# A change to a kernel

A Trainium2 kernel in raw Bass. Each change is traced through the code before it is run; then its result is given, and at the end why.

## The inputs

From the reference program:

~~~python
kernel_name = 'mk_gnn_ffn_d1_gnn_r8_481e9d'
~~~

The reference program's inputs, by name, type and shape:

~~~text
x: float32 [12500, 256]
src: int32 [200000]
dst: int32 [200000]
edge_weight: float32 [200000]
L0_gnn_W1: float32 [256, 256]
L0_gnn_b1: float32 [256]
L0_gnn_W2: float32 [256, 256]
L0_gnn_b2: float32 [256]
L0_ffn_W1: float32 [256, 1024]
L0_ffn_b1: float32 [1024]
L0_ffn_Wg: float32 [1024, 8]
L0_ffn_bg: float32 [8]
L0_ffn_Wd: float32 [8, 1024, 256]
L0_ffn_bd: float32 [8, 256]
~~~

## The kernel

This version passes the check below. Parts that the changes do not touch are left out, as marked.

~~~python
import concourse.bass as bass
from concourse import mybir
from contextlib import ExitStack
P = 128
def bass_gnn_then_routed_ffn(
    nc: bass.Bass,
    x: bass.AP,
    src: bass.AP,
    dst: bass.AP,
    edge_weight: bass.AP,
    gnn_W1: bass.AP,
    gnn_b1: bass.AP,
    gnn_W2: bass.AP,
    gnn_b2: bass.AP,
    ffn_W1: bass.AP,
    ffn_b1: bass.AP,
    ffn_Wg: bass.AP,
    ffn_bg: bass.AP,
    ffn_Wd: bass.AP,
    ffn_bd: bass.AP,
    out: bass.AP,
):
    f32, i32, i16 = mybir.dt.float32, mybir.dt.int32, mybir.dt.int16
    ALU, ACT, AX = mybir.AluOpType, mybir.ActivationFunctionType, mybir.AxisListType
    N, C = x.shape
    E = dst.shape[0]
    HID = ffn_W1.shape[1]
    NX = ffn_Wg.shape[1]
    KC = C // P
    KH = HID // P
    T = 4
    GE = T * P
    W = 96
    SLOTS = 8
    HALF = SLOTS // 2
    ITERS = -(-E // (GE * SLOTS))
    NG = ITERS * SLOTS
    NH = NG // HALF
    NB = -(-N // P)
    LAST = N - (NB - 1) * P
    NPAD = NB * P
    LEAD = 3
    DEPTH = 5
    AGG = NPAD + W
    LATE = DEPTH + 1
    NRING = 3
    HA = (NB - LATE) // 2
    CLEAR = AGG * 17 // 32
    GCH = -(-NG // P)
    AHEAD = 4
    TBL = NG + AHEAD * HALF
    FULL_ROWS = E // GE
    LAST_EDGES = E - FULL_ROWS * GE
    FIRST_GATHERS = [max(1, -(-(E - (NG - 1 - u) * GE) // P)) if E < (NG - u) * GE else T for u in range(HALF)]
    FEWER = [T - n for n in FIRST_GATHERS] + [0] * HALF
    BODY = (GCH - 1) * P
    TAILG = NG - BODY
    NT = NB + NX - 1
    QB = 4
    RING = 2 * QB
    LB = 7
    PAY = HID + C
    FAR = float(NT * P)
    PG = P + NX
    PERB = 512 // PG
    FUSED = 2 * PERB
    EPS = 1e-5
    PACK = 14
    KWIN = (N - 1) // W
    LNT = 7
    LNR = LNT * P
    LNC = NB // LNT
    RAWI = LNC // 2 + 1
    LNSHORT = LNC * LNR - N
    assert NH - 1 + LEAD >= NB and LATE + 2 * HA == NB
    assert SLOTS == 2 * HALF and HALF == 4 and NB < 256 and NPAD < (1 << PACK)
    assert NB % (2 * LB) == 0 and C + (KH - FUSED) * P <= 512 and 0 < TAILG <= 32 and FULL_ROWS > BODY
    assert NB == LNC * LNT and LNC == 2 * (RAWI - 1) and RAWI % 2 == 0 and LNC == 14 and NT % RING == 1 and NH < P
    assert ITERS % 2 == 1 and ITERS > RAWI + 2 and RAWI % 4 == 0 and E > (NG - SLOTS) * GE
    xn_d = nc.dram_tensor("xn_scratch", [N, C], f32, kind="Internal").ap()
    h1_d = nc.dram_tensor("h1_scratch", [NPAD, C], f32, kind="Internal").ap()
    gate_d = nc.dram_tensor("gate_scratch", [NB, P], f32, kind="Internal").ap()
    pay_d = nc.dram_tensor("pay_scratch", [NPAD, PAY], f32, kind="Internal").ap()
    ctx = ExitStack()
    with ctx:
        def sb(name, shape, dt=f32):
            return ctx.enter_context(nc.sbuf_tensor(name, shape, dt))
        def ps(name, shape):
            return ctx.enter_context(nc.psum_tensor(name, shape, f32))
        def sem(name):
            return ctx.enter_context(nc.semaphore(name))
        aggT = sb("aggT", [P, KC, AGG])
        rows = sb("rows", [P, SLOTS, T, C])
        tdst = sb("tdst", [P, T, TBL])
# ... lines 95 to 97 left out
        S = sb("S", [P, HALF, T, W])
# ... lines 99 to 102 left out
        wins = sb("wins", [1, NG, 2], i32)
        wg1 = sb("wg1", [P, KC, C])
        wg2 = sb("wg2", [P, KC, C])
        w1 = sb("w1", [P, KC, HID])
        identg = sb("identg", [P, KH, PG])
        b1col = sb("b1col", [P, KH])
        brow = sb("brow", [P, 2 * C + NX])
        zb = sb("zb", [P, C])
# ... lines 111 to 113 left out
        upto = sb("upto", [P, P])
        zeros = sb("zeros", [P, KC, P])
        stage = sb("stage", [P, KC, P])
        zneg = sb("zneg", [P, C])
        zexp = sb("zexp", [P, C])
        work = sb("work", [P, 16 * C])
        HT = work[:, 0:HID].rearrange("p (k n) -> p k n", k=KH)
        hid = work[:, HID:2 * HID].rearrange("p (k n) -> p k n", k=KH)
        payh = work[:, 2 * HID:3 * HID]
        w0 = 3 * HID
        xnT = work[:, w0:w0 + C].rearrange("p (k n) -> p k n", k=KC)
        xn2, x1, xb = (work[:, w0 + C * n:w0 + C * (n + 1)] for n in (1, 2, 3))
        hout = payh[:, 0:C]
# ... lines 127 to 132 left out
        LG = sb("LG", [P, NB + DEPTH + 1, NX])
        lgflat = LG[:, :, :].rearrange("p b e -> p (b e)")
        lg0 = 0
        def of_logits(*shape):
            nonlocal lg0
            n = 1
            for d in shape:
                n *= d
            lg0 += n
            assert lg0 <= (NB + DEPTH + 1) * NX
            return lgflat[:, lg0 - n:lg0]
# ... lines 144 to 159 left out
        RW = GCH * GE
        def table(n, dt=f32):
            v = flat[:, n * RW:(n + 1) * RW]
            return (v if dt is f32 else v.bitcast(dt)).rearrange("p (c e) -> p c e", c=GCH)
        rdst_i, rsrc_i, rwgt, rdst, rsrc, rrel = table(0, i32), table(1, i32), table(2), table(3), table(4), table(5)
        def gvec(n, dt=f32):
            v = flat[:, 6 * RW + n * GCH:6 * RW + (n + 1) * GCH]
            return v if dt is f32 else v.bitcast(dt)
        def grow(n, dt=f32):
            v = work[0:1, n * GCH * P:(n + 1) * GCH * P]
            return v if dt is f32 else v.bitcast(dt)
        rflat = rows[:, :, :, :].rearrange("p s t c -> p (s t c)")
        def gate(n):
            return rflat[:, n * NB * NX:(n + 1) * NB * NX].rearrange("p (b e) -> p b e", e=NX)
        def per_node(n):
            return rflat[:, 7 * NB * NX + n * NB:7 * NB * NX + (n + 1) * NB]
        wdk = flat[:, 0:NX * KH * C].rearrange("p (k xc) -> p k xc", k=KH)
        o1 = NX * KH * C
        bd = flat[:, o1:o1 + NX * C]
        o2 = o1 + NX * C
        obuf = flat[:, o2:o2 + QB * C].rearrange("p (b c) -> p b c", b=QB)
        payx = flat[:, o2 + QB * C:o2 + QB * C + QB * PAY].rearrange("p (b f) -> p b f", b=QB)
        o3 = o2 + QB * C
        lane_is = flat[:, o3:o3 + NRING * LB * P].rearrange("p (s b n) -> p s b n", s=NRING, b=LB)
        o4 = o3 + NRING * LB * P
        in_tile = [work[:, at:at + LB * NT].rearrange("p (b n) -> p b n", b=LB) for at in (0, LB * NT, 3 * HID)]
        tile_is = flat[:, o4:o4 + NRING * LB * NT].rearrange("p (s b n) -> p s b n", s=NRING, b=LB)
        HTx = work[:, 0:2 * HID].rearrange("p (b k n) -> p b k n", b=2, k=KH)
        assert KC == 2 and max(o3 + QB * PAY, o4 + NRING * LB * NT) <= KC * AGG and 6 * RW + 8 * GCH <= KC * AGG
        assert 8 * GCH * P <= 16 * C and 7 * NB * NX + 16 * NB <= SLOTS * T * C
        pA = ps("pA", [P, 2, 512])
        pZ = ps("pZ", [P, 512])
        pT = ps("pT", [P, 512])
        pB = ps("pB", [P, 1024])
        pC = ps("pC", [P, 1024])
        pOV = pZ[:, C:C + KC * W]
        pROW = (pC[0:1, 0:NG], pT[0:1, 0:NG])
        pL = pT[:, 0:NT]
        pG = pZ[0:NB, 0:P]
        pF = pC[:, :].rearrange("p (b n) -> p b n", b=2)[:, :, 0:PERB * PG].rearrange("p b (c g) -> p b c g", g=PG)
        pLG = pZ[:, C + KC * W:C + KC * W + NX]
        def group_sum(u):
            at = u % 2 * C
            return pA[:, u // 2, at:at + KC * W]
        block = ctx.enter_context(nc.Block())
        s_held = {e.engine: sem(f"held_{n}") for n, e in
                  (("sync", nc.sync), ("pool", nc.gpsimd), ("dve", nc.vector), ("act", nc.scalar))}
        s_const = sem("constants_ready")
        NCONST = 10 + sum(n > 0 for n in FEWER)
        s_rows_clear = sem("edge_rows_padded")
        s_rows = [sem(f"edge_rows_loaded_{n}") for n in ("src", "dst", "weight")]
        s_w = sem("weights_loaded")
        s_tchain = sem("dve_table_step")
        s_float = sem("edge_rows_float")
        s_rel = sem("edge_rows_relative")
        s_tT = sem("table_transposed")
        s_tcopied = sem("table_copied")
        s_gvec = sem("group_vectors_ready")
        s_grow = sem("group_rows_ready")
        s_regs = sem("register_table_ready")
        s_tbl_clear = sem("tables_cleared")
        s_st = sem("row_statistics_taken")
        s_var = sem("row_variance_ready")
        s_std = sem("row_std_ready")
        s_rstd = sem("row_rstd_ready")
        s_nmr = sem("row_scales_ready")
        s_na = sem("rows_normalised")
        s_xin = sem("x_chunk_loaded")
        s_xs = sem("x_chunk_statistics_taken")
        s_xvar = sem("x_chunk_variance_ready")
        s_xstd = sem("x_chunk_std_ready")
        s_xrstd = sem("x_chunk_rstd_ready")
        s_xnmr = sem("x_chunk_scales_ready")
# ... lines 233 to 247 left out
        s_zexp = [sem(f"Z_exp_ready_{l}") for l in range(2)]
        s_zb = [sem(f"Z_biased_{l}") for l in range(2)]
        s_zneg = [sem(f"Z_negative_part_{l}") for l in range(2)]
        s_elu = [sem(f"elu_ready_{l}") for l in range(2)]
# ... lines 252 to 264 left out
        s_gelu = sem("hidden_activated")
        s_log = sem("logits_ready")
        s_lgp = sem("logits_parts_ready")
        s_lg = sem("logits_copied")
# ... lines 269 to 299 left out
        def need(eng, semaphore, value):
            if isinstance(value, int) and value < 1:
                return
            eng.wait_ge(semaphore, value)
        def hold(eng, semaphore, value):
            if isinstance(value, int) and value < 1:
                return
            eng.wait_ge(semaphore, value)
            if not isinstance(value, int):
                eng.sem_inc(s_held[eng.engine], 1)
        class Steps:
            def __init__(self, eng, semaphore):
                self.eng, self.sem, self.base, self.n = eng, semaphore, 0, 0
            def then(self, ins, own=False):
                self.n += 1
                ins.then_inc(self.sem, 1)
                (hold if own else need)(self.eng, self.sem, self.base + self.n)
        def within(value, low, high):
            return nc.s_assert_within(value, low, high, skip_runtime_bounds_check_because=
                                      "windows end at the group's largest dst, which is below the number of nodes")
        def runs(eng, count):
            yield 0
            with eng.Fori(1, count - 1) as i:
                yield i
            yield count - 1
        def block_of(j):
            return bass.ds(j * -P + (NB - 1) * P, P)
        def flows(k, j):
            return not isinstance(j, int) or j - k < NB
        def half_flags(eng, layer, h):
            v = eng.value_load(regs[0:1, bass.ds(h, 1), 0 if layer else 3], min_val=0, max_val=(1 << 17) - 1)
            return v >> 16, (v >> 8) & 255, v & 255
        def overflow_windows(eng, g):
            ws = eng.value_load(wins[0:1, bass.ds(g, 1), 0], min_val=0, max_val=NG * P)
            we = eng.value_load(wins[0:1, bass.ds(g, 1), 1], min_val=0, max_val=NG * P)
            return ws, we
        def ticks(eng, start, end, tick):
            with eng.If(start < end):
                with eng.Fori(start, end) as j:
                    tick(nc.s_assert_within(j, 0, NB - 1, skip_runtime_bounds_check_because=
                                            "the table's last end is the number of blocks"))
        @block.sync
        def _(sp):
            tables = ((rsrc_i, src, s_rows[0]), (rdst_i, dst, s_rows[1]), (rwgt, edge_weight, s_rows[2]))
            def body(to, frm, done):
                sp.dma_start(to[:, 0:GCH - 1, :],
                             frm[0:BODY * GE].rearrange("(c p e) -> p c e", p=P, e=GE)).then_inc(done, 16)
            def tail(to, frm, done):
                sp.dma_start(to[0:FULL_ROWS - BODY, GCH - 1, :],
                             frm[BODY * GE:FULL_ROWS * GE].rearrange("(p e) -> p e", e=GE)).then_inc(done, 16)
                sp.dma_start(to[FULL_ROWS - BODY:FULL_ROWS - BODY + 1, GCH - 1, 0:LAST_EDGES],
                             frm[FULL_ROWS * GE:E].rearrange("(a e) -> a e", a=1)).then_inc(done, 16)
# ... lines 352 to 358 left out
            for to, frm in ((wg1, gnn_W1), (wg2, gnn_W2), (w1, ffn_W1),
                            (identg[:, :, P:PG], ffn_Wg)):
                sp.dma_start(to[:, :, :], frm.rearrange("(k p) n -> p k n", p=P)).then_inc(s_w, 16)
            for at, frm in ((0, gnn_b1), (C, gnn_b2), (2 * C, ffn_bg)):
# ... lines 363 to 378 left out
            def load_x(j):
                if isinstance(j, int) and j == 0:
                    sp.dma_start(xb[0:LAST, :], x[(NB - 1) * P:N, :]).then_inc(s_xb, 16)
                else:
                    sp.dma_start(xb, x[block_of(j), :]).then_inc(s_xb, 16)
# ... lines 384 to 398 left out
            for j in range(DEPTH):
                blocks_io(j, lambda: load_x(j), x1_rows=j > 0, hidden_rows=False)
            with sp.Fori(DEPTH, NB) as j:
                blocks_io(j, lambda: load_x(j))
            for j in range(NB, NB + DEPTH):
                blocks_io(j, x1_rows=j == NB)
            sp.wait_ge(s_stage[1], NB + 1)
            for k in range(KH):
                sp.dma_start(wdk[:, k, :].rearrange("p (x c) -> p x c", x=NX),
                             ffn_Wd[:, k * P:(k + 1) * P, :].rearrange("x p c -> p x c")).then_inc(s_wd, 16)
# ... lines 409 to 415 left out
        def _(pool):
# ... lines 417 to 438 left out
            def gathers(layer, source, h, quarter, first=False):
                half = quarter % 2
                for u in range(HALF):
                    s = half * HALF + u
                    if u == 0:
                        hold(pool, s_idx[layer], h + 1)
                    hold(pool, s_mm[layer], HALF * h + u + 1)
                    for t in range(FIRST_GATHERS[u] if first else T):
                        at = idx[:, quarter, u, t:t + 1]
                        pool.indirect_dma_start(rows[:, s, t, :], None, source,
                                                bass.IndirectOffsetOnAxis(at, 0))\
                            .then_inc(s_gath[layer][s], 16)
            def halves(layer, source, low, high):
                for h in range(low, high):
                    gathers(layer, source, h, h % 4)
            def rounds(layer, source, low, high):
                with pool.Fori(low // 4, high // 4) as r:
                    for n in range(4):
                        gathers(layer, source, 4 * r + (low % 4 + n), (low + n) % 4)
            RAWH = 2 * RAWI + 1
            LOOPS = (RAWH - 2) // 4 * 4 + 2
# ... lines 460 to 472 left out
            def gather(t, q, r):
                hold(pool, s_ids, t + 1)
                pool.indirect_dma_start(payx[:, q, :], None, pay_d,
                                        bass.IndirectOffsetOnAxis(ids[:, r:r + 1], 0)).then_inc(s_pg[q], 16)
            def gather_gates(t, q, r):
                pool.indirect_dma_start(gates[:, q:q + 1], None, gate_d.rearrange("b (p a) -> (b p) a", a=1),
                                        bass.IndirectOffsetOnAxis(ids[:, r:r + 1], 0)).then_inc(s_gg[q], 16)
            def scatter(t, q, r):
                hold(pool, s_o, t + 3)
                pool.indirect_dma_start(out, bass.IndirectOffsetOnAxis(ids[:, r:r + 1], 0), obuf[:, q, :],
                                        None, bounds_check=N - 1, oob_is_err=False).then_inc(s_out[q], 16)
# ... lines 484 to 499 left out
        def _(act):
            def copy_table(n):
                c = n % GCH
                cnt = P if c < GCH - 1 else TAILG
                act.wait_ge(s_tT, n + 1)
                at = NG - c * P - cnt
                act.activation((tsrc, twgt, tdst)[n // GCH][:, :, at:at + cnt],
                               pB[:, (n % 2) * 512:(n % 2 + 1) * 512].rearrange("p (t g) -> p t g", t=T)[:, :, 0:cnt],
                               ACT.Copy).then_inc(s_tcopied, 1)
# ... lines 509 to 517 left out
            def stage_block(layer, j, h):
                act.wait_ge(s_add[layer], HALF * h + HALF)
                hold(act, s_z[layer], j + 1)
                act.activation(stage[:, :, :], aggT[:, :, block_of(j)],
                               ACT.Copy).then_inc(s_stage[layer], 1)
            def exponent(layer, j):
                act.wait_ge(s_zb[layer], j + 2)
                act.wait_ge(s_elu[layer], j + 1)
                act.activation(zneg[:, :], zb[:, :], ACT.Relu, scale=-1.0).then_inc(s_zneg[layer], 1)
                act.wait_ge(s_zneg[layer], j + 1)
                act.activation(zexp[:, :], zneg[:, :], ACT.Exp, scale=-1.0).then_inc(s_zexp[layer], 1)
            def tick1(j, h):
                if flows(0, j):
                    stage_block(0, j, h)
                exponent(0, j)
                if flows(0, j):
                    hold(act, s_stage[0], j + 2)
                    act.activation(aggT[:, :, block_of(j)], zeros[:, :, :], ACT.Copy).then_inc(s_blkclear, 1)
            def tick2(j, h):
                if flows(0, j):
                    stage_block(1, j, h)
                if flows(1, j):
                    exponent(1, j)
                if flows(2, j):
                    act.wait_ge(s_var2, j + 1)
                    act.wait_ge(s_xn2, j + 1)
                    act.activation(bstd[:, 0:1], bmv[:, 1:2], ACT.Sqrt, bias=epsc[:, :]).then_inc(s_std2, 1)
                act.wait_ge(s_hback, j + 2)
                act.wait_ge(s_payfree, j + 1)
                act.activation(payh[:, 0:FUSED * P].rearrange("p (b c n) -> p b c n", b=2, n=P), pF[:, :, :, 0:P],
                               ACT.Copy)
                act.activation(payh[:, FUSED * P:], pT[:, C:C + (KH - FUSED) * P], ACT.Copy).then_inc(s_payc, 1)
                if flows(4, j):
                    act.wait_ge(s_hb, j + 2)
                    act.wait_ge(s_log, j + 2)
                    act.activation(HT, hid, ACT.Gelu).then_inc(s_gelu, 1)
            for sm in (s_stage[0], s_zexp[0], s_stage[1], s_zexp[1], s_std2, s_gelu, s_payc):
                act.sem_inc(sm, 1)
            def chunk_rows(c):
                at = c * LNR - ((c + 3) >> 4) * LNSHORT - ((c + 2) >> 4) * LNR
                return bass.ds(at if isinstance(c, int) else nc.s_assert_within(
                    at, 0, N - LNR, skip_runtime_bounds_check_because="the last chunk ends at the last row"), LNR)
            def load_chunk(c, buf):
                act.dma_start(xc[buf], x[chunk_rows(c), :].rearrange("(p t) f -> p t f", t=LNT)).then_inc(s_xin, 16)
            def row_root(pair, s):
                act.wait_ge(s_var, pair + 1)
                act.activation(std[:, s:s + 2, :], mv[:, s:s + 2, :, 1], ACT.Sqrt, bias=epsc[:, :]).then_inc(s_std, 1)
            def row_normalise(pair, s):
                act.wait_ge(s_nmr, pair + 1)
                for n in range(2):
                    for t in range(T):
                        last = act.activation(rows[:, s + n, t, :], rows[:, s + n, t, :], ACT.Identity,
                                              bias=nmr[:, s + n, t:t + 1], scale=rstd[:, s + n, t:t + 1])
                    last.then_inc(s_na, 1)
            def chunk_root(c):
                act.wait_ge(s_xvar, c + 1)
                act.activation(xstd[:, :], xmv[:, :, 1], ACT.Sqrt, bias=epsc[:, :]).then_inc(s_xstd, 1)
            def chunk_normalise(c, buf):
                act.wait_ge(s_xnmr, c + 1)
                for t in range(LNT):
                    last = act.activation(xc[buf][:, t, :], xc[buf][:, t, :], ACT.Identity,
                                          bias=xnmr[:, t:t + 1], scale=xrstd[:, t:t + 1])
                last.then_inc(s_xna, 1)
            def chunk_store(c, buf):
                hold(act, s_xna, c + 1)
                act.dma_start(xn_d[chunk_rows(c), :].rearrange("(p t) f -> p t f", t=LNT), xc[buf])\
                   .then_inc(s_xst, 16)
# ... lines 585 to 613 left out
            for layer in range(2):
                with act.Fori(0 if layer else RAWI, ITERS) as i:
                    for half in range(2):
                        h = 2 * i + half
                        _, start, end = half_flags(act, layer, h)
                        ticks(act, start, end, lambda j: (tick1, tick2)[layer](j, h))
                _, start, end = half_flags(act, layer, NH)
                ticks(act, start, end, lambda j: (tick1, tick2)[layer](j, NH))
                if layer == 0:
                    tick1(NB, None)
            act.wait_ge(s_dlog, 1)
            act.activation(gate(1)[:, LATE:, :], gate(0)[:, LATE:, :], ACT.Exp).then_inc(s_gexp, 1)
            for j in range(NB, NB + DEPTH):
                tick2(j, None)
                if j == NB + DEPTH - 2:
                    act.preload_act_table(ACT.Exp)
            act.wait_ge(s_dlog, 2)
            act.activation(gate(1)[:, 0:LATE, :], gate(0)[:, 0:LATE, :], ACT.Exp).then_inc(s_gexp, 1)
            NUM = per_node(12)
# ... lines 633 to 642 left out
            def copy_half(t, b2):
                act.wait_ge(s_eT, t + 1)
                act.wait_ge(s_y, t + 1)
                act.activation(HTx[:, b2, 0:KH // 2, :],
                               (pB, pC)[b2][:, 0:512].rearrange("p (k n) -> p k n", k=KH // 2),
                               ACT.Copy).then_inc(s_eTa, 1)
            with act.Fori(0, NT // 2) as i:
# ... lines 650 to 653 left out
        def _(dve):
# ... lines 655 to 658 left out
            def stage_idx(layer, h, at):
                to = idx[:, bass.ds(at, 1), :, :].rearrange("p a g t -> p (a g) t")
                v.tensor_copy(to, tsrc[:, :, bass.ds(h * HALF, HALF)].rearrange("p t g -> p g t"))\
                 .then_inc(s_idx[layer], 1)
            def tables():
# ... lines 664 to 670 left out
                LO, HI, D, Q = gvec(0), gvec(1), gvec(2), gvec(3)
# ... lines 672 to 695 left out
            dve.wait_ge(s_const, 4)
            v.tensor_copy(identg[:, :, 0:P], ident[:, :].unsqueeze(1).to_broadcast([P, KH, P])).then_inc(s_const, 1)
            dve.wait_ge(s_const, NCONST)
            dve.wait_ge(s_tcopied, 3 * GCH)
            dve.wait_ge(s_tbl_clear, 3)
            def build_S(layer, g, half):
                dve.wait_ge(s_mm[layer], g + (SLOTS - HALF + 1))
                for t in range(T):
                    last = v.tensor_scalar(S[:, half, t, :], iota_w[:, :], tdst[:, t, bass.ds(g, 1)],
                                           twgt[:, t, bass.ds(g, 1)], ALU.is_equal, ALU.mult)
                last.then_inc(s_S[layer], 1)
            def overflow(layer, g, base):
                ws, we = overflow_windows(dve, g)
                with dve.If(ws < we):
                    with dve.Fori(ws, we) as w:
# ... lines 711 to 720 left out
                        far = aggT[:, :, bass.ds(at, W)]
                        v.tensor_tensor(far, far, pOV.rearrange("p (k n) -> p k n", k=KC), ALU.add)\
                         .then_inc(s_ovadd[layer], 1)
                        hold(dve, s_ovadd[layer], w + 1)
            def bases_of(h, u):
                pair = dve.value_load(regs[0:1, bass.ds(h, 1), 1 + u // 2], min_val=0,
                                      max_val=(1 << 2 * PACK) - 1)
                return [nc.s_assert_within(one, 0, N - 1, skip_runtime_bounds_check_because=
                                           "a dst is below the number of nodes")
                        for one in (pair & ((1 << PACK) - 1), pair >> PACK)]
            def wide_groups(layer, h):
                hold(dve, s_add[layer], HALF * h + HALF)
                for u in range(0, HALF, 2):
                    bases = bases_of(h, u)
                    for n in range(2):
                        overflow(layer, HALF * h + u + n, bases[n])
            def pair_ready(layer, h, u):
                bases = bases_of(h, u)
                dve.wait_ge(s_mm[layer], HALF * h + u + 2 + SLOTS)
                return bases
            def add_group(layer, h, u, base):
                g = HALF * h + u
                hold(dve, s_add[layer], g + HALF)
                to = aggT[:, :, bass.ds(base, W)]
                v.tensor_tensor(to, to, group_sum(u).rearrange("p (k n) -> p k n", k=KC), ALU.add)\
                 .then_inc(s_add[layer], 1)
            def next_matrices(layer, h, u):
                for n in range(2):
                    build_S(layer, HALF * h + HALF + u + n, u + n)
            def row_statistics(pair, s, value):
                for n in range(2):
                    dve.wait_ge(s_gath[0][s + n], value - 16 * FEWER[s + n])
                    for t in range(T):
                        last = v.bn_stats(stats[:, s + n, t, :], rows[:, s + n, t, :])
                last.then_inc(s_st, 1)
                hold(dve, s_st, pair + 1)
                for n in range(2):
                    for t in range(T):
                        last = v.bn_aggr(mv[:, s + n, t, :], stats[:, s + n, t, :])
                last.then_inc(s_var, 1)
            def row_scales(pair, s):
                dve.wait_ge(s_std, pair + 1)
                v.reciprocal(rstd[:, s:s + 2, :], std[:, s:s + 2, :]).then_inc(s_rstd, 1)
                dve.wait_ge(s_rstd, pair + 1)
                v.scalar_tensor_tensor(out=nmr[:, s:s + 2, :], in0=mv[:, s:s + 2, :, 0], scalar=-1.0,
                                       in1=rstd[:, s:s + 2, :], op0=ALU.mult, op1=ALU.mult).then_inc(s_nmr, 1)
            def chunk_statistics(c, buf):
                dve.wait_ge(s_xin, 16 * (c + 1))
                for t in range(LNT):
                    last = v.bn_stats(xstats[:, t, :], xc[buf][:, t, :])
                last.then_inc(s_xs, 1)
                hold(dve, s_xs, c + 1)
                for t in range(LNT):
                    last = v.bn_aggr(xmv[:, t, :], xstats[:, t, :])
                last.then_inc(s_xvar, 1)
            def chunk_scales(c):
                dve.wait_ge(s_xstd, c + 1)
                v.reciprocal(xrstd[:, :], xstd[:, :]).then_inc(s_xrstd, 1)
                dve.wait_ge(s_xrstd, c + 1)
                v.scalar_tensor_tensor(out=xnmr[:, :], in0=xmv[:, :, 0], scalar=-1.0, in1=xrstd[:, :],
                                       op0=ALU.mult, op1=ALU.mult).then_inc(s_xnmr, 1)
            def z_biased(layer, j):
                dve.wait_ge(s_z[layer], j + 1)
                dve.wait_ge(s_zexp[layer], j + 1)
                dve.wait_ge(s_elu[layer], j + 1)
                v.tensor_tensor(zb[:, :], pZ[:, 0:C], brow[:, layer * C:(layer + 1) * C], ALU.add)\
                 .then_inc(s_zb[layer], 1)
            def elu(layer, j, to):
                dve.wait_ge(s_zneg[layer], j + 1)
                v.tensor_scalar(zb[:, :], zb[:, :], 0.0, None, ALU.max).then_inc(s_eln[layer], 1)
                if layer == 0:
                    dve.wait_ge(s_free[0], j + 1)
                dve.wait_ge(s_eln[layer], j + 1)
                dve.wait_ge(s_zexp[layer], j + 2)
                return v.scalar_tensor_tensor(out=to, in0=zexp[:, :], scalar=-1.0, in1=zb[:, :],
                                              op0=ALU.add, op1=ALU.add)
            def tick1(j):
                z_biased(0, j)
                elu(0, j, hout).then_inc(s_elu[0], 1)
            bc = Steps(dve, s_tick)
            def logits_before(j):
                dve.wait_ge(s_payc, j + 1)
                dve.wait_ge(s_log, j + 1)
                v.tensor_reduce(lgpart[:, 0, :], pF[:, :, :, P:PG].rearrange("p b c e -> p e b c"),
                                axis=AX.XY, op=ALU.add)
                v.tensor_tensor(lgpart[:, 1, :], pLG, brow[:, 2 * C:2 * C + NX], ALU.add).then_inc(s_lgp, 1)
                dve.wait_ge(s_lgp, j + 1)
                v.tensor_tensor(LG[:, bass.ds(j * -1 + (NB + DEPTH), 1), :].rearrange("p b e -> p (b e)"), lgpart[:, 0, :],
                                lgpart[:, 1, :], ALU.add).then_inc(s_lg, 1)
            def tick2(j, between=None):
                bc.base, bc.n = 3 * j, 0
                if flows(1, j):
                    z_biased(1, j)
                logits_before(j)
                if between:
                    between()
                if flows(3, j):
                    dve.wait_ge(s_xT, j + 1)
                    dve.wait_ge(s_hT, j + 1)
                    v.tensor_copy(xnT, pT[:, 0:C].rearrange("p (k n) -> p k n", k=KC)).then_inc(s_xTc, 1)
                if flows(4, j):
                    dve.wait_ge(s_hT, j + 1)
                    dve.wait_ge(s_gelu, j + 1)
                    v.tensor_tensor(hid, pB[:, :].rearrange("p (k n) -> p k n", k=KH),
                                    b1col[:, :].unsqueeze(2).to_broadcast([P, KH, P]), ALU.add).then_inc(s_hb, 1)
                if flows(1, j):
                    bc.then(elu(1, j, zb[:, :]))
                if flows(2, j):
                    dve.wait_ge(s_std2, j + 2)
                    bc.then(v.reciprocal(bstd[:, 1:2], bstd[:, 0:1]))
                    dve.wait_ge(s_xT, j + 1)
                    v.tensor_scalar(xn2, x1, bmv[:, 0:1], bstd[:, 1:2], ALU.subtract, ALU.mult).then_inc(s_xn2, 1)
                if flows(1, j):
                    dve.wait_ge(s_xb, 16 * (j + 1))
                    dve.wait_ge(s_free[1], j + 1)
                    dve.wait_ge(s_xn2, j + 2)
                    v.tensor_tensor(x1, zb[:, :], xb, ALU.add).then_inc(s_elu[1], 1)
                    dve.wait_ge(s_elu[1], j + 2)
                    bc.then(v.bn_stats(bstat[:, :], x1), own=True)
                    v.bn_aggr(bmv[:, :], bstat[:, :]).then_inc(s_var2, 1)
            for u in range(HALF):
                build_S(0, u, u)
            row_statistics(0, 0, 16 * T)
            dve.wait_ge(s_grow, 1)
            LOr, HIr, NVf, INC, STA = grow(1, i32), grow(0), grow(2), grow(3), grow(4)
            tc.then(v.tensor_copy(LOr[:, 0:NG], pROW[0]))
# ... lines 847 to 859 left out
            A, B, R = grow(5), grow(6), grow(7, i32)
            FL = grow(2)
            FLX = (grow(1), grow(2))
# ... lines 863 to 885 left out
            for word, ends, to in ((0, A1, 3), (1, A, 0)):
                F = FLX[word]
# ... lines 888 to 891 left out
            tc.then(v.memset(work[:, LNT * C:2 * HID + C], 0.0))
            tc.then(v.memset(pZ[:, :], 0.0))
            tc.then(v.memset(pT[:, 0:C], 0.0))
            v.memset(bmv[:, :], 1.0).then_inc(s_regs, 1)
            for sm in (s_zb[0], s_zb[1], s_xn2, s_hb, s_elu[0], s_elu[1], s_var2, s_xTc, s_lg):
                dve.sem_inc(sm, 1)
            dve.sem_inc(s_o, 2)
            dve.wait_ge(s_regs, 1)
            dve.wait_ge(s_aggclear, 3)
            for layer in range(2):
                if layer:
# ... lines 903 to 907 left out
                    for at in range(AHEAD):
                        stage_idx(layer, at, at)
                    tc.then(v.memset(pC[:, :], 0.0))
                dve.sem_inc(s_add[layer], HALF)
                if layer == 0:
# ... lines 913 to 940 left out
                def add_half(i, half, later):
                    h = 2 * i + half
                    ovf, start, end = half_flags(dve, layer, h)
                    with dve.If(ovf > 0):
                        wide_groups(layer, h)
                    ticks(dve, start, end, (tick1, tick2)[layer])
                    for u in range(0, HALF, 2):
                        bases = pair_ready(layer, h, u)
                        for n in range(2):
                            add_group(layer, h, u + n, bases[n])
                        if later:
                            next_matrices(layer, h, u)
# ... lines 953 to 958 left out
                _, start, end = half_flags(dve, layer, NH)
                ticks(dve, start, end, (tick1, tick2)[layer])
                if layer == 0:
                    tick1(NB)
# ... lines 963 to 966 left out
            EARLY, LAST_ONES, ALL = slice(LATE, NB), slice(0, LATE), slice(0, NB)
            def wide(a, b):
                return a[:, b].unsqueeze(2).to_broadcast([P, b.stop - b.start, NX])
            def across(a, b):
                return a.unsqueeze(1).to_broadcast([P, b.stop - b.start, NX])
            def less_max(b):
                gc.then(v.tensor_reduce(MXg[:, b], LG[:, b, :], axis=AX.X, op=ALU.max))
                v.tensor_tensor(DLg[:, b, :], LG[:, b, :], wide(MXg, b), ALU.subtract).then_inc(s_dlog, 1)
            def largest(b):
                gc.then(v.tensor_reduce(EMg[:, b], EXg[:, b, :], axis=AX.X, op=ALU.max))
                gc.then(v.tensor_tensor(SCg[:, b, :], EXg[:, b, :], wide(EMg, b), ALU.is_equal))
            def preferred(b):
                gc.then(v.tensor_tensor(SCg[:, b, :], SCg[:, b, :], across(prefer[:, :], b), ALU.mult))
                gc.then(v.tensor_reduce(SMXg[:, b], SCg[:, b, :], axis=AX.X, op=ALU.max))
            def one_choice(b):
                gc.then(v.tensor_tensor(SCg[:, b, :], SCg[:, b, :], wide(SMXg, b), ALU.is_equal))
            def valid_choice(b):
                v.tensor_tensor(OHg[:, b, :], SCg[:, b, :], wide(VAL, b), ALU.mult).then_inc(s_oh, 1)
            def gate_sums(b):
                gc.then(v.tensor_reduce(SMg[:, b], EXg[:, b, :], axis=AX.X, op=ALU.add))
                gc.then(v.reciprocal(RSg[:, b], SMg[:, b]))
            def running(experts, b):
                for e in experts:
                    last = v.tensor_tensor_scan(INCg[:, b, e], CNTg[:, b, e], CNTg[:, b, e], 0.0, ALU.add, ALU.bypass)
                gc.then(last)
            def chosen_places(b):
                gc.then(v.tensor_tensor(PLg[:, b, :], PLg[:, b, :], OHg[:, b, :], ALU.mult))
                gc.then(v.tensor_reduce(ATg[:, b], PLg[:, b, :], axis=AX.X, op=ALU.add))
            dve.wait_ge(s_lg, NB + 1)
            dve.wait_ge(s_mm[1], NG + SLOTS)
            less_max(EARLY)
            gc.then(v.tensor_scalar(VAL, node[:, :], float(N), None, ALU.is_lt))
            gc.then(v.tensor_scalar(FARV, VAL, -FAR, FAR, ALU.mult, ALU.add))
            gc.then(v.tensor_scalar(NUM, node[:, :], -float(N), None, ALU.add))
            tick2(NB)
            dve.wait_ge(s_gexp, 1)
            tick2(NB + 1, lambda: largest(EARLY))
            preferred(EARLY)
            tick2(NB + 2, lambda: one_choice(EARLY))
            valid_choice(EARLY)
            tick2(NB + 3, lambda: gate_sums(EARLY))
            tick2(NB + 4)
            dve.wait_ge(s_rank, 1)
            for n in range(2):
                last = v.tensor_copy(CNTg[:, LATE + n * HA:LATE + (n + 1) * HA, :],
                                     pA[:, n, 0:HA * NX].rearrange("p (b e) -> p b e", e=NX))
            last.then_inc(s_cnt, 1)
            dve.wait_ge(s_cnt, 1)
            running(range(0, 5), EARLY)
            logits_before(NB + DEPTH)
            dve.wait_ge(s_lg, NB + DEPTH + 2)
            less_max(LAST_ONES)
            running(range(5, NX), EARLY)
            dve.wait_ge(s_gexp, 2)
            largest(LAST_ONES)
            preferred(LAST_ONES)
            one_choice(LAST_ONES)
            valid_choice(LAST_ONES)
            dve.wait_ge(s_rank, 2)
            for n in range(2):
                b = slice(LATE + n * HA, LATE + (n + 1) * HA)
                last = v.tensor_tensor(PLg[:, b, :], INCg[:, b, :],
                                       pA[:, n, 0:HA * NX].rearrange("p (b e) -> p b e", e=NX), ALU.add)
            gc.then(last)
            chosen_places(EARLY)
            dve.wait_ge(s_rank, 3)
            late_counts, late_ranks = (p[:, 0:LATE * NX].rearrange("p (b e) -> p b e", e=NX) for p in (pC, pB))
            gc.then(v.tensor_copy(CNTg[:, 0:LATE, :], late_counts))
            gc.then(v.tensor_tensor(CNTg[:, 0, :], CNTg[:, 0, :], INCg[:, NB - 1, :], ALU.add))
            running(range(NX), LAST_ONES)
            n_e, tiles, ends, starts, first = (zexp[:, 8 * n:8 * n + NX] for n in range(5))
# ... lines 1038 to 1061 left out
                def blocks(a, width):
                    return a[:, c * LB:c * LB + LB].unsqueeze(2).to_broadcast([P, LB, width])
# ... lines 1064 to 1073 left out
            def stage_ids(t, r):
                v.tensor_copy(ids[:, r:r + 1], lists[:, bass.ds(t, 1)]).then_inc(s_ids, 1)
# ... lines 1076 to 1083 left out
            v.tensor_scalar(etab[0:1, :], ex, float(C), None, ALU.mult).then_inc(s_etr, 1)
            dve.wait_ge(s_wd, 16 * (KH + 1))
            dve.wait_ge(s_etr, 1)
            def copy_half(t, b2):
                dve.wait_ge(s_eT, t + 1)
                v.tensor_copy(HTx[:, b2, KH // 2:KH, :],
                              (pB, pC)[b2][:, 512:1024].rearrange("p (k n) -> p k n", k=KH // 2)).then_inc(s_eTd, 1)
            def output(t, q, nth):
                ec = dve.value_load(etab[0:1, bass.ds(t, 1)], min_val=0, max_val=(NX - 1) * C)
                dve.wait_ge(s_y, t + 3)
                v.tensor_tensor(obuf[:, q, :], pA[:, q % 2, 0:C], bd[:, bass.ds(ec, C)], ALU.add).then_inc(s_yb, 1)
                dve.wait_ge(s_gg[q], 16 * nth)
                dve.wait_ge(s_yb, t + 1)
                v.scalar_tensor_tensor(out=obuf[:, q, :], in0=obuf[:, q, :], scalar=gates[:, q:q + 1],
                                       in1=payx[:, q, HID:PAY], op0=ALU.mult, op1=ALU.add).then_inc(s_o, 1)
# ... lines 1099 to 1110 left out
        def _(pe):
            mm = nc.tensor.matmul
            for layer in range(2):
                pe.sem_inc(s_mm[layer], SLOTS)
            pe.wait_ge(s_const, 4)
            def transposed(n, rowtable, c):
                cnt = P if c < GCH - 1 else TAILG
                need(pe, s_tcopied, n - 1)
                for t in range(T):
                    at = (n % 2) * 512 + t * P
                    last = nc.tensor.transpose(pB[:, at:at + cnt], rowtable[0:cnt, c, t * P:(t + 1) * P],
                                               flip[0:cnt, P - cnt:P])
                last.then_inc(s_tT, 1)
# ... lines 1124 to 1133 left out
            for c in range(GCH):
                cnt = P if c < GCH - 1 else TAILG
                at = NG - c * P - cnt
                for to, vector in zip(pROW, (gvec(0), gvec(3))):
                    last = mm(to[:, at:at + cnt], vector[0:cnt, c:c + 1], flip[0:cnt, P - cnt:P],
                              start=True, stop=True)
            last.then_inc(s_grow, 1)
            pe.wait_ge(s_tcopied, 3 * GCH)
            pe.wait_ge(s_regs, 1)
            pe.wait_ge(s_const, NCONST)
            for sm in (s_xT, s_hT, s_z[0], s_z[1], s_log, s_hback):
                pe.sem_inc(sm, 1)
            pe.sem_inc(s_y, 2)
            def products(slot, Sx, to, semaphore):
                for k in range(KC):
                    for t in range(T):
                        last = mm(to[:, k * W:(k + 1) * W], rows[:, slot, t, k * P:(k + 1) * P], Sx[:, t, :],
                                  start=(t == 0), stop=(t == T - 1))
                last.then_inc(semaphore, 1)
            def z_part(layer, j):
                wg = (wg1, wg2)[layer]
                pe.wait_ge(s_stage[layer], j + 2)
                pe.wait_ge(s_zb[layer], j + 2)
                for k in range(KC):
                    last = mm(pZ[:, 0:C], stage[:, k, :], wg[:, k, :], start=(k == 0), stop=(k == KC - 1))
                last.then_inc(s_z[layer], 1)
            def tick1(j):
                z_part(0, j)
            def tick2(j):
                if flows(4, j - 1):
                    pe.wait_ge(s_gelu, j + 1)
                pe.wait_ge(s_payc, j + 1)
                pe.wait_ge(s_lg, j + 2)
                for m in range(FUSED):
                    mm(pF[:, m // PERB, m % PERB, :], HT[:, m, :], identg[:, m, :], start=True, stop=True)
                if flows(3, j):
                    pe.wait_ge(s_xTc, j + 2)
                for m in range(FUSED, KH):
                    at = C + (m - FUSED) * P
                    last = nc.tensor.transpose(pT[:, at:at + P], HT[:, m, :], ident[:, :])
                last.then_inc(s_hback, 1)
                if flows(1, j):
                    pe.wait_ge(s_zb[1], j + 2)
                for m in range(FUSED, KH):
                    last = mm(pLG, HT[:, m, :], identg[:, m, P:PG], start=(m == FUSED), stop=(m == KH - 1))
                last.then_inc(s_log, 1)
                if flows(3, j):
                    pe.wait_ge(s_hb, j + 2)
                    for m in range(KH):
                        for k in range(KC):
                            last = mm(pB[:, m * P:(m + 1) * P], w1[:, k, m * P:(m + 1) * P], xnT[:, k, :],
                                      start=(k == 0), stop=(k == KC - 1))
                    last.then_inc(s_hT, 1)
                if flows(0, j):
                    z_part(1, j)
                if flows(2, j):
                    pe.wait_ge(s_xn2, j + 2)
                    pe.wait_ge(s_payc, j + 2)
                    for k in range(KC):
                        last = nc.tensor.transpose(pT[:, k * P:(k + 1) * P], xn2[:, k * P:(k + 1) * P], ident[:, :])
                    last.then_inc(s_xT, 1)
            def rows_ready(layer, i, h, u, half, raw):
                if raw:
                    pe.wait_ge(s_na, HALF * h + u + 1)
                else:
                    pe.wait_ge(s_gath[layer][half * HALF + u], (i + 1) * (16 * T) - 16 * FEWER[half * HALF + u])
            def half_of(layer, i, half, raw, tick):
                h = 2 * i + half
                ovf, start, end = half_flags(pe, layer, h)
                with pe.If(ovf > 0):
                    for u in range(HALF):
                        ws, we = overflow_windows(pe, HALF * h + u)
                        with pe.If(ws < we):
                            with pe.Fori(ws, we) as w:
                                rows_ready(layer, i, h, u, half, raw)
                                pe.wait_ge(s_ovS[layer], w + 1)
                                products(half * HALF + u, Sov, pOV, s_ovmm[layer])
                            pe.wait_ge(s_ovadd[layer], we)
# ... lines 1212 to 1224 left out
            pe.wait_ge(s_na, HALF * (2 * RAWI + 1))
            for layer, tick in ((0, tick1), (1, tick2)):
                with pe.Fori(0 if layer else RAWI, ITERS) as i:
                    for half in range(2):
# ... lines 1229 to 1231 left out
            def early(what, n):
                b = slice(LATE + n * HA, LATE + (n + 1) * HA)
                return mm(pA[:, n, 0:HA * NX], what[:, :], gate(3)[:, b, :].rearrange("p b e -> p (b e)"),
                          start=True, stop=True)
            def late(to, what):
                return mm(to[:, 0:LATE * NX], what[:, :], gate(3)[:, 0:LATE, :].rearrange("p b e -> p (b e)"),
                          start=True, stop=True)
            for j in range(NB, NB + DEPTH):
                tick2(j)
                if j == NB + DEPTH - 2:
                    pe.wait_ge(s_oh, 1)
# ... lines 1243 to 1252 left out
            late(pB, upto)
            late(pC, ones).then_inc(s_rank, 1)
            pe.wait_ge(s_xTc, NB + 3)
            for c in range(NB // LB):
# ... lines 1257 to 1259 left out
                for k in range(LB):
                    last = mm(pL, lane_is[:, n, k, :], tile_is[:, n, k, :],
                              start=(c == 0 and k == 0), stop=(c == NB // LB - 1 and k == LB - 1))
                last.then_inc(s_lmm, 1)
            pe.wait_ge(s_gfin, 1)
            nc.tensor.transpose(pG, per_node(4), ident[:, :]).then_inc(s_gT, 1)
            pe.wait_ge(s_wd, 16 * (KH + 1))
            pe.wait_ge(s_etr, 1)
            def transpose_tile(i, q):
                pe.wait_ge(s_pg[q], 16 * (i + 1))
                for m in range(KH):
                    last = nc.tensor.transpose((pB, pC)[q % 2][:, m * P:(m + 1) * P],
                                               payx[:, q, m * P:(m + 1) * P], ident[:, :])
                last.then_inc(s_eT, 1)
            def expert(t, q):
                ec = pe.value_load(etab[0:1, bass.ds(t, 1)], min_val=0, max_val=(NX - 1) * C)
                pe.wait_ge(s_o, t + 1)
                pe.wait_ge(s_eTa, t + 1)
                pe.wait_ge(s_eTd, t + 1)
                for m in range(KH):
                    last = mm(pA[:, q % 2, 0:C], HTx[:, q % 2, m, :], wdk[:, m, bass.ds(ec, C)],
                              start=(m == 0), stop=(m == KH - 1))
                last.then_inc(s_y, 1)
            transpose_tile(0, 0)
# ... lines 1284 to 1288 left out
_INS = ['x', 'src', 'dst', 'edge_weight', 'L0_gnn_W1', 'L0_gnn_b1', 'L0_gnn_W2', 'L0_gnn_b2',
        'L0_ffn_W1', 'L0_ffn_b1', 'L0_ffn_Wg', 'L0_ffn_bg', 'L0_ffn_Wd', 'L0_ffn_bd']
def kernel(**inputs):
# ... lines 1292 to 1297 left out
    for name in _INS:
        a = _np.ascontiguousarray(inputs[name])
        arrays[f"in_{name}_dram"] = a
        args.append(nc.dram_tensor(f"in_{name}_dram", a.shape, _mybir.dt.from_np(a.dtype), kind="ExternalInput").ap())
    args.append(nc.dram_tensor("out_0_dram", inputs['x'].shape, _mybir.dt.float32, kind="ExternalOutput").ap())
# ... lines 1303 to 1307 left out
~~~

## The check

Each version is built for the chip and then run in the instruction-level simulator with its race detector on. The run must end, and the outputs must be finite and agree with the reference within bounds. A version can fail by a data race, a semaphore race, a deadlock, NaN or inf, wrong values, a read of memory that it has not written, or a refusal by the build. The simulator fills memory that was never written with NaN and refuses most reads of bytes that still belong to an earlier tile. The race detector takes semaphore waits and drains, with what follows from them, as order. Queue order serves between TensorE's matmuls and transposes, except in the row-tile case below; on another engine it does not order a compute instruction's write after an earlier compute instruction's read, whatever the distance. It also counts as data races, when nothing orders them, two engines on one PSUM bank and 32-partition quadrant, reads included; two matmuls from different row tiles of one tiling mode into one bank and quadrant; and two Pool instructions in which different Q7 cores both read or both write the same 16 partitions, the cores being counted from each operand's start partition. A wait on an engine's compute instruction covers its earlier compute instructions. Most reads of SBUF or PSUM bytes last written under another tensor's name are refused, padding included.

## Change 1, to the kernel above

~~~diff
--- before.py
+++ after.py
@@ -809,9 +809,9 @@
                                 lgpart[:, 1, :], ALU.add).then_inc(s_lg, 1)
             def tick2(j, between=None):
                 bc.base, bc.n = 3 * j, 0
+                logits_before(j)
                 if flows(1, j):
                     z_biased(1, j)
-                logits_before(j)
                 if between:
                     between()
                 if flows(3, j):
@@ -1000,9 +1000,11 @@
             gc.then(v.tensor_scalar(NUM, node[:, :], -float(N), None, ALU.add))
             tick2(NB)
             dve.wait_ge(s_gexp, 1)
-            tick2(NB + 1, lambda: largest(EARLY))
+            tick2(NB + 1)
+            largest(EARLY)
             preferred(EARLY)
-            tick2(NB + 2, lambda: one_choice(EARLY))
+            tick2(NB + 2)
+            one_choice(EARLY)
             valid_choice(EARLY)
             tick2(NB + 3, lambda: gate_sums(EARLY))
             tick2(NB + 4)
~~~

### Trace

1. The diff by hunk.
   - `tick2` on the Vector queue: `logits_before(j)` now precedes `z_biased(1, j)`. Touched: `pF` (in `pC`), `pLG` and `pZ[:, 0:C]` (both in tensor `pZ`), `lgpart`, `LG`, `zb`, and semaphores s_payc, s_log, s_lgp, s_lg, s_z[1], s_zexp[1], s_elu[1], s_zb[1].
   - Tail: `largest(EARLY)` and `one_choice(EARLY)` leave the `between` slot and follow `tick2(NB + 1)` and `tick2(NB + 2)`. Touched: EXg, EMg, SCg, SMXg in SBUF and the `gc` steps.

2. Deadlock from the swap? At j=0, `dve.wait_ge(s_payc, j + 1)` and `dve.wait_ge(s_log, j + 1)` need 1, which the `sem_inc(sm, 1)` seeds give. `logits_before(0)` raises s_lg to 2 (seed 1), which PE's `pe.wait_ge(s_lg, j + 2)` needs. Then z_biased(1, j) runs where flows holds (printed flows(1, 0) is true for an integer below NB+1). At middle j=50, s_log ≥ 51 comes from PE tick2(49), which needs s_zb[1] ≥ 51 from z_biased(1, 49), already issued. No cycle.

3. Does the value of `pLG` survive? PE tick2(j) overwrites it only after s_lg ≥ j+2, hence after logits_before(j) is complete. `z_part` begins with start=True; the Trainium skill's PSUM page says this clears bits, not data, and the pLG group is closed by then. The finite values are sound.

4. Banks. `pZ = ps("pZ", [P, 512])` is 2 KiB per partition, one bank. The assertions give KC=2, so C=256; W=96. `z_part` writes columns 0 to 255, and `pLG` starts at 256+192=448. Different columns, same bank, all four quadrants. So every Vector read of `pLG` must be ordered against every PE `z_part`.

5. Who ordered that before? PE tick2(j-1) issues the pLG matmuls with `last.then_inc(s_log, 1)` (s_log becomes j+1), then the w1 products, then `z_part(1, j-1)` with `last.then_inc(s_z[layer], 1)` (s_z becomes j+1). The old Vector order met `dve.wait_ge(s_z[layer], j + 1)` in z_biased(1, j) before reading pLG. Now only s_log ≥ j+1 and s_payc ≥ j+1 come first, and s_log fires before z_part(1, j-1).

6. Does s_payc carry the missing order? ACT tick2(j-1) raises s_payc to j+1 after `act.wait_ge(s_hback, j + 1)` in effect, and s_hback is raised by PE before the pLG matmuls. Its stage_block(1, j-1) holds only s_z ≥ j. z_part(1, j-1) is not covered.

7. Do waits between ticks carry it? `pair_ready` waits on s_mm, and could cover z_part if PE's products follow its tick; half_of is partly left out, so this is not settled for middle halves. The final trip needs no hidden line. Blocks run backwards (`block_of(j)` is block NB-1-j), and block 0 at j=NB-1 takes the last groups, so `stage_block`'s `s_add` wait suggests it falls in the tick group at NH. The printed Vector and ACT code shows ticks at NH followed by no add.

8. Trace of j=NB. Vector: after the NH ticks, `dve.wait_ge(s_lg, NB + 1)` is its own engine's count, and `dve.wait_ge(s_mm[1], NG + SLOTS)` is met by products issued before that last tick. less_max and the three scalars wait on own steps. tick2(NB) enters logits_before(NB): s_payc ≥ NB+1, s_log ≥ NB+1, then reads pLG. PE, in tick2(NB-1), has raised s_log to NB+1 and still has w1 products and z_part(1, NB-1) to issue; flows(0, NB-1) is true.

9. Could z_part itself wait for that read? It needs s_stage[1] ≥ NB+1 (ACT stage_block of NB-1) and s_zb[1] ≥ NB+1 (z_biased(1, NB-1)). Neither follows logits_before(NB). The Vector tail of tick2(NB-1) waits s_xT ≥ NB and s_hT ≥ NB, both PE tick2(NB-2). So a PE write and a Vector read of the pZ bank are unordered in both directions. By the PSUM page, disjoint columns of one bank and quadrant still collide.

10. The tail moves. `largest(EARLY)` follows `dve.wait_ge(s_gexp, 1)` and precedes preferred; `one_choice(EARLY)` still precedes valid_choice, and each write ends in a `gc.then` wait. valid_choice's s_oh is awaited by PE after tick2(NB+DEPTH-2) = tick2(NB+3), whose Vector needs come later on the same queue but do not wait on s_oh. These moves close.

11. Weighing: the single fault is the lost s_z order before the pLG read. It stands on printed waits at j=NB, and also wherever two ticks share a half. No deadlock or value change competes with it. The forecast is a data race reported as a PSUM bank conflict on `pZ` between `z_part(1, j-1)` and the `pLG` read in `logits_before(j)`.

Verdict before the run: it fails with a data race (chance of passing: 5 in 100).

### Result

The version failed with a data race.

~~~text
PsumBankConflict: PSUM bank conflict (core 0): DVE READ(pZ) and the earlier PE WRITE(pZ) both use PSUM bank 2, partitions 0-31, and nothing orders them: the earlier instruction is PE instruction #3480 and engine DVE is only synchronized with PE instructions through #3462.
Prior Instruction I-17217 :  PE Matmult out=[dt.float32@pZ_set:[[512, 128], [1, 256]]] in=[dt.float32@wg2_set+256:[[512, 128], [1, 256]], dt.float32@stage_set+128:[[256, 128], [1, 128]]] start_tensor_calc=False stop_tensor_calc=True tile_size=(128, 128) tile_position=(0, 0)  update:S[Z_ready_1]++1
Current Instruction I-12142 : DVE TensorTensor out=[dt.float32@lgpart_set+8:[[16, 128], [1, 8]]] in=[dt.float32@pZ_set+448:[[512, 128], [1, 8]], dt.float32@brow_set+512:[[520, 128], [1, 8]]] op=AluOpType.add  update:S[logits_parts_ready]++1
~~~

## Trying a fix

Steps 5 and 8 found it: PE #3480 is the second `z_part` matmul, update `Z_ready_1`; #3462 fits the s_log matmul, 16 w1 products and two `z_part` matmuls earlier.

~~~diff
--- before.py
+++ after.py
@@ -810,4 +810,6 @@
             def tick2(j, between=None):
                 bc.base, bc.n = 3 * j, 0
+                if flows(1, j):
+                    dve.wait_ge(s_z[1], j + 1)
                 logits_before(j)
                 if flows(1, j):
~~~

The added wait counts `z_part(1, j-1)`, so its write precedes the `pLG` read; `z_part(1, j)` still waits for s_zb[1] ≥ j+2, raised after that read. At j=0 the seed meets the wait, and ticks beyond NB have no newer `z_part`. The old order already made this wait first, so a cycle is unlikely. The remaining risk is a left-out line that relied on the former order of s_zb and s_lg; the printed waits show no such use. Chance of passing: 93 in 100.

The patched version passed the check.

The run confirms the simulator's verdict, not a chip's, where the patched version was not run. The patch cures the fault: the wait supplies the missing order and `logits_before(j)` still comes first. It gives up one overlap: the `pF` reduction, in another bank, now also waits for `z_part(1, j-1)`. Placed between that reduction and the `pLG` add, the wait would spare it; that placement was not run. No run tested the tail moves alone.

## Why change 1 failed

The deciding rule, that two engines on one bank and quadrant need order even at disjoint columns, is in the check, and the message shows it on columns 0 to 255 and 448 to 455 of `pZ`. In the passing kernel, `dve.wait_ge(s_z[layer], j + 1)` in `z_biased(1, j)` came before the read.

A chip would be exposed too: the PSUM page says overlapping accesses raise `PSUM_COLLISION` and colliding reads return wrong data. No chip run shows whether they overlap in a given execution.

The trace in hindsight. The forecast was right. Steps 4 and 5 decided it, and they hold. Step 7's "The final trip needs no hidden line" is too strong: PE's ticks at NH, and their place after the products, are in left-out lines. Step 7 leaned on a guess ("suggests it falls in the tick group at NH"); step 8's "met by products issued before that last tick" rests on the same left-out lines. Step 11's "It stands on printed waits at j=NB, and also wherever two ticks share a half" repeats the overstatement, since the place of PE's ticks is not printed. None of these was needed to see the missing wait. The result names the pair but not the trip. The patched version passed with that wait put back ahead of `logits_before(j)`, which bears out the cause.

To carry over. When an access to PSUM is moved ahead of another step, list the waits that step held, and check every read or write of the same bank and quadrant by another engine, including those issued after the semaphore that the moved access now waits on.
